# A change to a kernel

A Trainium2 kernel in Tile for eight cores. Each change is traced through the code before it is run; then its result is given, and at the end why.

## The inputs

From the reference program:

~~~python
kernel_name = 'mk_decoder_preln_d1_seqx_r8_6ad89b'
~~~

The reference program's inputs, by name, type and shape, before any split over the cores:

~~~text
x: bfloat16 [16, 128, 256]
ctx_2048: bfloat16 [16, 128, 256]
L0_attn_q_a_w: bfloat16 [256, 192]
L0_attn_q_a_ln_w: bfloat16 [192]
L0_attn_q_b_w: bfloat16 [192, 6144]
L0_attn_kv_a_w: bfloat16 [256, 128]
L0_attn_kv_a_ln_w: bfloat16 [64]
L0_attn_kv_b_w: bfloat16 [64, 8192]
L0_attn_o_w: bfloat16 [4096, 256]
L0_xattn_time_decay: bfloat16 [256]
L0_xattn_time_first: bfloat16 [256]
L0_ffn_Wr: bfloat16 [256, 8]
L0_ffn_Wg: bfloat16 [8, 256, 176]
L0_ffn_Wu: bfloat16 [8, 256, 176]
L0_ffn_Wd: bfloat16 [8, 176, 256]
L0_ffn_Sg: bfloat16 [256, 704]
L0_ffn_Su: bfloat16 [256, 704]
L0_ffn_Sd: bfloat16 [704, 256]
L0_ffn_Wsg: bfloat16 [256, 1]
~~~

## The kernel

This version passes the check below.

~~~python
import numpy as np
import ml_dtypes
from concourse import mybir
import concourse.bass as bass
F32 = mybir.dt.float32
BF16 = mybir.dt.bfloat16
ACT = mybir.ActivationFunctionType
ALU = mybir.AluOpType
AX = mybir.AxisListType
GROUPS = [list(range(8))]
NEG = -1.0e30
A8 = ("core_a", "core_b", "hbm")
def input_shard_spec():
    return {
        "x": (A8, None, None),
        "ctx_2048": (A8, None, None),
        "L0_attn_q_b_w": (None, A8),
        "L0_attn_kv_b_w": (None, A8),
        "L0_attn_o_w": (A8, None),
    }
def _tables():
    t = np.arange(128, dtype=np.float64)
    inv = 1.0 / 10000.0 ** (np.arange(0, 64, 2, dtype=np.float64) / 64)
    ang = t[:, None] * inv[None, :]
    cos, sin = np.cos(ang), np.sin(ang)
    f32 = np.concatenate([np.eye(128), cos, cos, -sin, sin], axis=1).astype(np.float32)
    bf = np.concatenate([np.eye(128), np.tile(cos.T, (4, 1)), np.tile(sin.T, (4, 1))], axis=1)
    sel = np.zeros((9, 17 * 128))
    for f in range(1408):
        sel[f // 176, f] = 0.5
    sel[8, 1408:2112] = 0.5
    return f32, bf.astype(ml_dtypes.bfloat16), sel.astype(ml_dtypes.bfloat16)
def kernel(tc, ins, outs):
    nc = tc.nc
    out = outs[0]
    g = lambda n: ins["L0_" + n][tuple(slice(None) for _ in ins["L0_" + n].shape)]
    tabf_np, tabb_np, sel_np = _tables()
    tabf_d = nc.inline_tensor(tabf_np, name="tabf")
    tabb_d = nc.inline_tensor(tabb_np, name="tabb")
    sel_d = nc.inline_tensor(sel_np, name="seltab")
    with (
        tc.sbuf_pool(name="w", bufs=1) as W,
        tc.sbuf_pool(name="s1", bufs=1) as S1,
        tc.sbuf_pool(name="s2", bufs=2) as S2,
        tc.sbuf_pool(name="s3", bufs=3) as S3,
        tc.sbuf_pool(name="s4", bufs=4) as S4,
        tc.psum_pool(name="psc", bufs=4) as PSC,
        tc.psum_pool(name="ppt", bufs=1) as PPT,
        tc.psum_pool(name="ppo", bufs=1) as PPO,
        tc.psum_pool(name="pmm", bufs=2) as PMM,
    ):
        def mmt(shape, dt=F32):
            return PMM.tile(shape, dt, tag="mm", name="mm")
        def sct(shape, dt=F32):
            return PSC.tile(shape, dt, tag="sc", name="sc")
        allR = W.tile([128, 8, 2, 4, 64], BF16, name="allR")
        allL = W.tile([128, 8, 2, 4, 64], BF16, name="allL")
        allV = W.tile([128, 8, 2, 256], BF16, name="allV")
        qaT = W.tile([128, 2, 2, 128], BF16, name="qaT")
        nc.vector.memset(allR[96:128], 0.0)
        nc.gpsimd.memset(allL[96:128, 0:4], 0.0)
        nc.vector.memset(allL[96:128, 4:8], 0.0)
        nc.vector.memset(qaT[96:128], 0.0)
        mhalf = W.tile([128, 4], F32, name="mhalf")
        nc.gpsimd.memset(mhalf[:], -0.5)
        one4 = W.tile([128, 4], F32, name="one4")
        nc.gpsimd.memset(one4[:], 1.0)
        warm_ = W.tile([128, 4], F32, name="warmpow")
        nc.gpsimd.tensor_tensor(out=warm_[:], in0=one4[:], in1=mhalf[:], op=ALU.pow)
        with tc.block(schedule_with_timeline_sim=True):
            qb = W.tile([96, 2, 768], BF16, name="qb")
            kvb = W.tile([64, 4, 256], BF16, name="kvb")
            ow = W.tile([128, 4, 256], BF16, name="ow")
            tabb = W.tile([128, 384], BF16, name="tabb")
            tabf = W.tile([128, 256], F32, name="tabf")
            xs = W.tile([128, 2, 256], BF16, name="xs")
            wa = W.tile([128, 2, 320], BF16, name="wa")
            nc.sync.dma_start(out=xs[:], in_=ins["x"][:, :, :].rearrange("b t c -> t b c"))
            nc.scalar.dma_start(out=tabb[:], in_=tabb_d[:, :])
            nc.sync.dma_start(out=qb[:], in_=g("attn_q_b_w").rearrange("(k p) n -> p k n", p=96))
            nc.scalar.dma_start(out=kvb[:], in_=g("attn_kv_b_w").rearrange("r (h n) -> r h n", h=4))
            nc.sync.dma_start(out=wa[:, :, 0:192], in_=g("attn_q_a_w").rearrange("(p k) n -> p k n", k=2))
            nc.scalar.dma_start(out=wa[:, :, 192:320], in_=g("attn_kv_a_w").rearrange("(p k) n -> p k n", k=2))
            nc.scalar.dma_start(out=ow[:], in_=g("attn_o_w").rearrange("(h p) n -> p h n", p=128))
            nc.sync.dma_start(out=tabf[:], in_=tabf_d[:, :])
            qln = W.tile([96, 2], BF16, name="qln")
            nc.sync.dma_start(out=qln[:], in_=g("attn_q_a_ln_w").rearrange("(k p) -> p k", p=96), allow_slow_non_contiguous=True)
            kln = W.tile([128, 64], BF16, name="kln")
            nc.scalar.dma_start(out=kln[:], in_=g("attn_kv_a_ln_w").unsqueeze(0).to_broadcast([128, 64]))
            cx = W.tile([128, 2, 256], BF16, name="cx")
            nc.sync.dma_start(out=cx[:], in_=ins["ctx_2048"][:, :, :].rearrange("b t c -> t b c"))
            tdb = W.tile([128, 2, 2], BF16, name="tdb")
            nc.scalar.dma_start(out=tdb[:, 0, :], in_=g("xattn_time_decay").rearrange("(p k) -> p k", k=2))
            nc.scalar.dma_start(out=tdb[:, 1, :], in_=g("xattn_time_first").rearrange("(p k) -> p k", k=2))
            wr = W.tile([128, 2, 9], BF16, name="wr")
            nc.sync.dma_start(out=wr[:, :, 0:8], in_=g("ffn_Wr").rearrange("(p k) n -> p k n", k=2), allow_slow_non_contiguous=True)
            nc.sync.dma_start(out=wr[:, :, 8:9], in_=g("ffn_Wsg").rearrange("(p k) n -> p k n", k=2), allow_slow_non_contiguous=True)
            sel = W.tile([128, 17, 128], BF16, name="sel")
            wg = W.tile([128, 2, 2176], BF16, name="wg")
            wu = W.tile([128, 2, 2176], BF16, name="wu")
            wd = W.tile([128, 17, 256], BF16, name="wd")
            def load_ffn(after):
                ds = []
                for (dst, rt, sh) in ((wg, "ffn_Wg", "ffn_Sg"), (wu, "ffn_Wu", "ffn_Su")):
                    for k in range(2):
                        ds.append(nc.sync.dma_start(
                            out=dst[:, k, 0:1408].rearrange("p (e f) -> p e f", e=8),
                            in_=g(rt).rearrange("e (p k) f -> k p e f", k=2)[k],
                        ))
                    ds.append(nc.sync.dma_start(out=dst[:, :, 1408:2112], in_=g(sh).rearrange("(p k) f -> p k f", k=2)))
                ds.append(nc.sync.dma_start(out=wd[:, 0:11, :], in_=g("ffn_Wd").rearrange("e f n -> (e f) n").rearrange("(j p) n -> p j n", p=128)))
                ds.append(nc.sync.dma_start(out=wd[:, 11:16, :], in_=g("ffn_Sd")[0:640, :].rearrange("(j p) n -> p j n", p=128)))
                ds.append(nc.sync.dma_start(out=wd[0:64, 16, :], in_=g("ffn_Sd")[640:704, :]))
                for d in ds:
                    tc.add_manual_dep(d.ins, after.ins.name, mybir.DependencyInfo(mybir.DependencyClass.Sync, mybir.DependencyReason.DATA), reason="weights after the exchange")
            identb = tabb[:, 0:128]
            cosT = tabb[:, 128:256]
            sinT = tabb[:, 256:384]
            identf = tabf[:, 0:128]
            cosK = tabf[:, 128:192]
            sinK = tabf[:, 192:256]
            def after(inst, dep):
                tc.add_manual_dep(inst.ins, dep.ins.name, mybir.DependencyInfo(mybir.DependencyClass.NoSync, mybir.DependencyReason.DATA), reason="order")
            def rsq(dst, src, eps, n, nm):
                tmp = S1.tile([128, 4], F32, name="rsqtmp" + nm)
                nc.gpsimd.tensor_scalar(out=tmp[:, 0:n], in0=src, scalar1=eps, scalar2=None, op0=ALU.add)
                return nc.gpsimd.tensor_tensor(out=dst, in0=tmp[:, 0:n], in1=mhalf[:, 0:n], op=ALU.pow)
            def layernorm(src, dst, nm):
                st = S1.tile([128, 6], F32, name="st_" + nm)
                nc.vector.bn_stats(out=st[:], in_=src)
                mv = S1.tile([128, 2], F32, name="mv_" + nm)
                nc.vector.bn_aggr(out=mv[:], in_=st[:])
                rs = S1.tile([128, 1], F32, name="rs_" + nm)
                rsq(rs[:], mv[:, 1:2], 1e-5, 1, nm)
                nmr = S1.tile([128, 1], F32, name="nmr_" + nm)
                nc.gpsimd.tensor_scalar(out=nmr[:], in0=mv[:, 0:1], scalar1=rs[:], scalar2=-1.0, op0=ALU.mult, op1=ALU.mult)
                nc.scalar.activation(dst, src, ACT.Identity, scale=rs[:], bias=nmr[:])
            def warm(src, n):
                pw_ = PPO.tile([128, 256], F32, tag="po", name="po")
                for _ in range(n):
                    nc.tensor.matmul(pw_[:], lhsT=identb, rhs=src, start=True, stop=True)
            CK = W.tile([128, 2, 65], BF16, name="CK")
            KT = W.tile([128, 2, 3, 128], BF16, name="KT")
            vT = W.tile([128, 2, 2, 128], F32, name="vT")
            qlnf = W.tile([96, 2], F32, name="qlnf")
            kd = W.tile([128, 2, 3, 2, 64], BF16, name="kdA")
            sc = W.tile([128, 2, 2], F32, name="sclA")
            ss = W.tile([128, 2, 2], F32, name="ssA")
            pqs = [None, None]
            def norm_x(b):
                st = W.tile([128, 6], F32, name="stA%d" % b)
                mv = W.tile([128, 2], F32, name="mvA%d" % b)
                rs = W.tile([128, 1], F32, name="rsA%d" % b)
                nc.vector.bn_stats(out=st[:], in_=xs[:, b, :])
                nc.vector.bn_aggr(out=mv[:], in_=st[:])
                rsq(rs[:], mv[:, 1:2], 1e-5, 1, "A%d" % b)
                xn = W.tile([128, 256], BF16, name="xnA%d" % b)
                nc.vector.tensor_scalar(out=xn[:], in0=xs[:, b, :], scalar1=mv[:, 0:1], scalar2=rs[:], op0=ALU.subtract, op1=ALU.mult)
                return xn
            def make_q(b, xn):
                pt = sct([128, 2, 128], BF16)
                for k in range(2):
                    nc.tensor.transpose(pt[:, k, :], xn[:, k::2], identb)
                xnT = W.tile([128, 2, 128], BF16, name="xnT%d" % b)
                nc.vector.tensor_copy(xnT[:], pt[:])
                pq = sct([128, 320])
                pqs[b] = pq
                for k in range(2):
                    nc.tensor.matmul(pq[:], lhsT=xnT[:, k, :], rhs=wa[:, k, :], start=(k == 0), stop=(k == 1))
                junk = S2.tile([128, 192], BF16, name="junk")
                nc.scalar.activation(junk[:], pq[:, 0:192], ACT.Square, scale=192.0 ** -0.5, accum_out=ss[:, b, 0:1])
                rsq(sc[:, b, 0:1], ss[:, b, 0:1], 1e-6, 1, "B%d" % b)
                junk = S2.tile([128, 192], BF16, name="junk")
                nc.scalar.activation(junk[:, 0:64], pq[:, 192:256], ACT.Square, scale=0.125, accum_out=ss[:, b, 1:2])
                if b == 0:
                    nc.vector.tensor_scalar(out=qlnf[:], in0=qln[:], scalar1=192.0 ** -0.5, scalar2=None, op0=ALU.mult)
                qa = W.tile([128, 192], BF16, name="qaA%d" % b)
                nc.scalar.activation(qa[:], pq[:, 0:192], ACT.Copy, scale=sc[:, b, 0:1])
                ptq = sct([96, 2, 128], BF16)
                for k in range(2):
                    nc.tensor.transpose(ptq[:, k, :], qa[:, 96 * k:96 * k + 96], identb)
                nc.scalar.activation(qaT[0:96, 0, b, :], ptq[:, 0, :], ACT.Copy, scale=qlnf[:, 0:1])
                return nc.vector.tensor_scalar(out=qaT[0:96, 1, b, :], in0=ptq[:, 1, :], scalar1=qlnf[:, 1:2], scalar2=None, op0=ALU.mult), xnT
            def make_k(b):
                pq = pqs[b]
                rsq(sc[:, b, 1:2], ss[:, b, 1:2], 1e-6, 1, "C%d" % b)
                r1 = S2.tile([128, 64], F32, name="r1")
                r2 = S2.tile([128, 64], F32, name="r2")
                nc.vector.tensor_tensor(out=r1[:], in0=pq[:, 256:320], in1=cosK, op=ALU.mult)
                nc.vector.tensor_tensor(out=r2[:, 0:32], in0=pq[:, 288:320], in1=sinK[:, 0:32], op=ALU.mult)
                nc.vector.tensor_tensor(out=r2[:, 32:64], in0=pq[:, 256:288], in1=sinK[:, 32:64], op=ALU.mult)
                nc.vector.tensor_tensor(out=kd[:, b, 1, 0, :], in0=r1[:], in1=r2[:], op=ALU.add)
                nc.vector.tensor_copy(kd[:, b, 2, 0, 0:32], kd[:, b, 1, 0, 32:64])
                nc.vector.tensor_scalar(out=kd[:, b, 2, 0, 32:64], in0=kd[:, b, 1, 0, 0:32], scalar1=-1.0, scalar2=None, op0=ALU.mult)
                nc.vector.scalar_tensor_tensor(out=kd[:, b, 0, 0, :], in0=pq[:, 192:256], scalar=sc[:, b, 1:2], in1=kln[:], op0=ALU.mult, op1=ALU.mult)
                nc.vector.tensor_copy(kd[:, b, :, 1, :], kd[:, b, :, 0, :])
                cp = nc.gpsimd.tensor_copy(CK[:, b, 0:64], kd[:, b, 0, 0, :])
                pt = PPT.tile([128, 3, 128], BF16, tag="pt", name="pt")
                for j in range(3):
                    nc.tensor.transpose(pt[:, j, :], kd[:, b, j, :, :].rearrange("p a d -> p (a d)"), identb)
                return nc.vector.tensor_copy(KT[:, b, :, :], pt[:]), cp
            xn0 = norm_x(0)
            mineR = W.tile([96, 2, 4, 64], BF16, name="mineR")
            mineL = W.tile([96, 2, 4, 64], BF16, name="mineL")
            mineV = W.tile([128, 2, 256], BF16, name="mineV")
            qT = W.tile([128, 4, 2, 96], BF16, name="qT")
            kvT = W.tile([128, 2, 4, 64], BF16, name="kvT")
            qb4 = qb[:].rearrange("p k (h n) -> p k h n", h=4)
            nc.vector.tensor_copy(mineR[:], qb4[:, :, :, 128:192])
            _, xnT0 = make_q(0, xn0)
            ps = sct([128, 4, 2, 96], BF16)
            for h in range(4):
                for k in range(2):
                    nc.tensor.transpose(ps[:, h, k, :], qb[:, k, h * 192:h * 192 + 128], identb[0:96, 0:96])
            nc.vector.tensor_copy(qT[:], ps[:])
            ps = sct([128, 2, 4, 64], BF16)
            for h in range(4):
                for v in range(2):
                    nc.tensor.transpose(ps[:, v, h, :], kvb[:, h, v * 128:v * 128 + 128], identb[0:64, 0:64])
            nc.vector.tensor_copy(kvT[:], ps[:])
            pw = mmt([96, 2, 4, 64])
            for h in range(4):
                for k in range(2):
                    nc.tensor.matmul(pw[:, k, h, :], lhsT=qT[:, h, k, :], rhs=kvT[:, 0, h, :], start=True, stop=True)
            nc.vector.tensor_copy(mineL[:], pw[:])
            pv = mmt([128, 2, 256])
            for h in range(4):
                r0 = 64 * (h % 2)
                nc.tensor.matmul(pv[r0:r0 + 64, h // 2, :], lhsT=kvT[:, 1, h, :], rhs=ow[:, h, :], start=True, stop=True)
            nc.scalar.copy(mineV[:], pv[:])
            fl = lambda t, p: t.rearrange(p)
            with tc.collective(replica_groups=GROUPS, shared_outs=[allR[:], allL[:], allV[:]], sems=3) as cc:
                sems = cc.sems
                incs = []
                for (dst, src, p, sem) in ((allR[0:96], mineR, "k h n", sems[0]), (allL[0:96], mineL, "k h n", sems[1]), (allV[:], mineV, "k n", sems[2])):
                    incs.append(cc.remote_dma_broadcast_einops(
                        dst.rearrange("p r %s -> p r (%s)" % (p, p)), src[:].rearrange("p %s -> p (%s)" % (p, p)),
                        remote_sem=sem, repeat="R p f -> S p R f"))
                for (dst, sem, inc) in zip((allR, allL, allV), sems, incs):
                    cc.wait_inc(sem, inc, acquire=[dst[:]])
            xn1 = norm_x(1)
            Qlat = W.tile([128, 2, 16, 128], BF16, name="Qlat")
            Qc = W.tile([128, 2, 16, 128], BF16, name="Qc")
            Qs = W.tile([128, 2, 16, 128], BF16, name="Qs")
            RC = W.tile([128, 2, 32], F32, name="RC")
            def proj(dst, src, b, gi):
                for i in range(4):
                    R, hp = 2 * gi + i // 2, i % 2
                    for k in range(2):
                        nc.tensor.matmul(
                            dst[:, i, :], lhsT=src[:, R, k, 2 * hp:2 * hp + 2, :].rearrange("p h n -> p (h n)"), rhs=qaT[:, k, b, :],
                            start=(k == 0), stop=(k == 1))
            def prj(b, gi):
                pX = sct([128, 4, 128])
                proj(pX, allR, b, gi)
                if gi % 2 or b:
                    src = S2.tile([128, 4, 128], BF16, name="X")
                    nc.scalar.copy(src[:], pX[:])
                else:
                    src = pX
                for (dst, tab) in ((Qc, cosT), (Qs, sinT)):
                    nc.vector.tensor_tensor(
                        out=dst[:, b, 4 * gi:4 * gi + 4, :], in0=src[:], in1=tab.unsqueeze(1).to_broadcast([128, 4, 128]), op=ALU.mult)
                pL = mmt([128, 4, 128])
                proj(pL, allL, b, gi)
                nc.scalar.copy(Qlat[:, b, 4 * gi:4 * gi + 4, :], pL[:])
            oT = W.tile([128, 2, 16, 128], BF16, name="oT")
            PTs, ons = {}, {}
            def scores(b, gi):
                sps = [sct([128, 4, 128]) for _ in range(2)]
                for j, Qx in enumerate((Qlat, Qc, Qs)):
                    for par in range(2):
                        r0 = 64 * par
                        nc.tensor.matmul(sps[par][:], lhsT=KT[r0:r0 + 64, b, j, :], rhs=Qx[r0:r0 + 64, b, 4 * gi:4 * gi + 4, :],
                                         start=(j == 0), stop=(j == 2))
                for par in range(2):
                    PT = S4.tile([128, 4, 128], BF16, name="PT")
                    nc.scalar.activation(PT[:], sps[par][:], ACT.Exp)
                    nc.gpsimd.affine_select(out=PT[:], in_=PT[:], pattern=[[0, 4], [1, 128]], base=0, channel_multiplier=-1, compare_op=ALU.is_ge, fill=0.0)
                    PTs[b, gi, par] = PT
            def pv_(b, gi):
                on = S3.tile([128, 4, 2, 64], BF16, name="on")
                ons[b, gi] = on
                for par in range(2):
                    PT = PTs[b, gi, par]
                    po = mmt([128, 4, 65])
                    for i in range(4):
                        nc.tensor.matmul(po[:, i, :], lhsT=PT[:, i, :], rhs=CK[:, b, :], start=True, stop=True)
                    rc = RC[:, b, gi * 8 + par * 4:gi * 8 + par * 4 + 4]
                    nc.vector.reciprocal(rc, po[:, :, 64])
                    nc.vector.tensor_tensor(out=on[:, :, par, :], in0=po[:, :, 0:64], in1=rc.unsqueeze(2).to_broadcast([128, 4, 64]), op=ALU.mult)
            def otr(b, gi):
                on = ons[b, gi]
                pt = PPT.tile([128, 4, 128], BF16, tag="pt", name="pt")
                for i in range(4):
                    nc.tensor.transpose(pt[:, i, :], on[:, i, :, :].rearrange("p a d -> p (a d)"), identb)
                if b == 0:
                    nc.vector.tensor_copy(oT[:, b, 4 * gi:4 * gi + 4, :], pt[:])
                else:
                    nc.scalar.copy(oT[:, b, 4 * gi:4 * gi + 4, :], pt[:])
            warm(xnT0[:].rearrange("p k t -> p (k t)"), 10)
            prj(0, 0)
            anchor_k, anchor_p = make_k(0)
            prj(0, 1)
            last, _ = make_q(1, xn1)
            load_ffn(last)
            anchor_k, anchor_p = make_k(1)
            nc.gpsimd.memset(CK[:, :, 64:65], 1.0)
            pt = sct([128, 2, 2, 128], BF16)
            for b in range(2):
                for k in range(2):
                    nc.tensor.transpose(pt[:, b, k, :], cx[:, b, k::2], identb)
            nc.scalar.copy(vT[:], pt[:])
            after(nc.gpsimd.memset(sel[:], 0.0), anchor_p)
            nc.scalar.dma_start(out=sel[0:9], in_=sel_d[:, :].rearrange("e (j f) -> e j f", j=17))
            after(nc.gpsimd.memset(wg[:, :, 2112:2176], 0.0), anchor_p)
            after(nc.gpsimd.memset(wu[:, :, 2112:2176], 0.0), anchor_p)
            after(nc.gpsimd.memset(wd[64:128, 16, :], 0.0), anchor_p)
            tdf = W.tile([128, 2, 2], F32, name="tdf")
            after(nc.vector.tensor_copy(tdf[:], tdb[:]), anchor_k)
            wrf = W.tile([128, 2, 9], F32, name="wrf")
            after(nc.vector.tensor_copy(wrf[:], wr[:]), anchor_k)
            wdec = W.tile([128, 2], F32, name="wdec")
            nc.scalar.activation(wdec[:], tdf[:, 0, :], ACT.Exp)
            nc.vector.tensor_scalar(out=wdec[:], in0=wdec[:], scalar1=-1.0, scalar2=None, op0=ALU.mult)
            xn2T = W.tile([128, 2, 2, 128], BF16, name="xn2T")
            x2 = W.tile([128, 2, 256], F32, name="x2")
            CT = W.tile([128, 2, 128], BF16, name="CT")
            C9s = [W.tile([128, 128], BF16, name="C9_%d" % b) for b in range(2)]
            for b in range(2):
                after(nc.gpsimd.memset(C9s[b][:], 0.0), anchor_p)
            def post(b):
                def bnk(shape, dt=F32):
                    if b == 0:
                        return PPO.tile(shape, dt, tag="po", name="po")
                    return PPT.tile(shape, dt, tag="pt", name="pt")
                pp = bnk([128, 256])
                for pr in range(16):
                    nc.tensor.matmul(pp[:], lhsT=oT[:, b, pr, :], rhs=allV[:, pr // 2, pr % 2, :], start=(pr == 0), stop=(pr == 15))
                x1 = S1.tile([128, 256], F32, name="x1_%d" % b)
                nc.vector.tensor_tensor(out=x1[:], in0=pp[:], in1=xs[:, b, :], op=ALU.add)
                kn = S1.tile([128, 256], F32, name="kn_%d" % b)
                layernorm(x1[:], kn[:], "x%d" % b)
                yield
                pk = bnk([128, 2, 128])
                for k in range(2):
                    nc.tensor.transpose(pk[:, k, :], kn[:, k::2], identf)
                kT = S1.tile([128, 2, 128], F32, name="kT_%d" % b)
                nc.scalar.copy(kT[:], pk[:])
                kU = S1.tile([128, 2, 128], F32, name="kU_%d" % b)
                for k in range(2):
                    nc.scalar.activation(kU[:, k, :], pk[:, k, :], ACT.Identity, bias=tdf[:, 1, k:k + 1])
                PP = S1.tile([128, 2, 129], F32, name="PP_%d" % b)
                AA = S1.tile([128, 2, 129], F32, name="AA_%d" % b)
                BB = S1.tile([128, 2, 129], F32, name="BB_%d" % b)
                after(nc.gpsimd.memset(PP[:, :, 0:1], -1e38), anchor_p)
                after(nc.gpsimd.memset(AA[:, :, 0:1], 0.0), anchor_p)
                after(nc.gpsimd.memset(BB[:, :, 0:1], 0.0), anchor_p)
                for k in range(2):
                    nc.vector.tensor_tensor_scan(out=PP[:, k, 1:129], data0=wdec[:, k:k + 1].to_broadcast([128, 128]), data1=pk[:, k, :], initial=-1e38, op0=ALU.add, op1=ALU.max)
                D = S1.tile([128, 4, 2, 128], F32, name="D_%d" % b)
                Q = S1.tile([128, 2, 128], F32, name="Q_%d" % b)
                prev, cur = PP[:, :, 0:128], PP[:, :, 1:129]
                for k in range(2):
                    nc.vector.scalar_tensor_tensor(out=D[:, 0, k, :], in0=PP[:, k, 0:128], scalar=wdec[:, k:k + 1], in1=PP[:, k, 1:129], op0=ALU.add, op1=ALU.subtract)
                nc.gpsimd.tensor_tensor(out=D[:, 1], in0=kT[:], in1=cur, op=ALU.subtract)
                yield
                E = S1.tile([128, 4, 2, 128], F32, name="E_%d" % b)
                nc.scalar.activation(E[:, 0:2], D[:, 0:2], ACT.Exp)
                nc.gpsimd.tensor_tensor(out=Q[:], in0=prev, in1=kU[:], op=ALU.subtract)
                nc.scalar.activation(D[:, 2], Q[:], ACT.Relu, scale=-1.0)
                nc.scalar.activation(D[:, 3], Q[:], ACT.Relu)
                nc.scalar.activation(E[:, 2:4], D[:, 2:4], ACT.Exp, scale=-1.0)
                AV = S1.tile([128, 2, 128], F32, name="AV_%d" % b)
                nc.gpsimd.tensor_tensor(out=AV[:], in0=E[:, 1], in1=vT[:, b], op=ALU.mult)
                n1 = D[:, 0]
                n2 = D[:, 1]
                d1 = D[:, 2]
                for k in range(2):
                    nc.vector.tensor_tensor_scan(out=BB[:, k, 1:129], data0=E[:, 0, k, :], data1=E[:, 1, k, :], initial=0.0, op0=ALU.mult, op1=ALU.add)
                nc.gpsimd.tensor_tensor(out=n2, in0=E[:, 3], in1=vT[:, b], op=ALU.mult)
                nc.vector.tensor_tensor(out=d1, in0=E[:, 2], in1=BB[:, :, 0:128], op=ALU.mult)
                nc.vector.tensor_tensor(out=d1, in0=d1, in1=E[:, 3], op=ALU.add)
                for k in range(2):
                    nc.vector.tensor_tensor_scan(out=AA[:, k, 1:129], data0=E[:, 0, k, :], data1=AV[:, k, :], initial=0.0, op0=ALU.mult, op1=ALU.add)
                nc.gpsimd.tensor_tensor(out=n1, in0=E[:, 2], in1=AA[:, :, 0:128], op=ALU.mult)
                nc.gpsimd.tensor_tensor(out=n1, in0=n1, in1=n2, op=ALU.add)
                y = D[:, 3]
                for k in range(2):
                    nc.vector.reciprocal(d1[:, k], d1[:, k])
                nc.vector.tensor_tensor(out=y, in0=n1, in1=d1, op=ALU.mult)
                yield
                py = bnk([128, 128, 2])
                for k in range(2):
                    nc.tensor.transpose(py[:, :, k], y[:, k, :], identf)
                nc.vector.tensor_tensor(out=x2[:, b, :], in0=py.rearrange("p c k -> p (c k)"), in1=x1[:], op=ALU.add)
                xn2 = S1.tile([128, 256], F32, name="xn2_%d" % b)
                layernorm(x2[:, b, :], xn2, "f%d" % b)
                pt = bnk([128, 2, 128])
                for k in range(2):
                    nc.tensor.transpose(pt[:, k, :], xn2[:, k::2], identf)
                xf = S1.tile([128, 2, 128], F32, name="xf_%d" % b)
                nc.scalar.copy(xf[:], pt[:])
                nc.gpsimd.tensor_copy(xn2T[:, :, b, :], xf[:])
                pr_ = bnk([128, 9])
                for k in range(2):
                    nc.tensor.matmul(pr_[:], lhsT=xf[:, k, :], rhs=wrf[:, k, :], start=(k == 0), stop=(k == 1))
                lg = pr_
                m8 = S1.tile([128, 8], F32, name="m8_%d" % b)
                nc.vector.max(out=m8[:], in_=lg[:, 0:8])
                C9 = C9s[b]
                nmx = S1.tile([128, 1], F32, name="nmx_%d" % b)
                nc.vector.tensor_scalar(out=nmx[:], in0=m8[:, 0:1], scalar1=-1.0, scalar2=None, op0=ALU.mult)
                ex = S1.tile([128, 8], F32, name="ex_%d" % b)
                sm = S1.tile([128, 2], F32, name="sm_%d" % b)
                nc.scalar.activation(ex[:], lg[:, 0:8], ACT.Exp, bias=nmx[:], accum_out=sm[:, 0:1])
                nc.scalar.activation(sm[:, 1:2], lg[:, 8:9], ACT.Tanh, scale=0.5)
                nc.gpsimd.tensor_scalar(out=C9[:, 8:9], in0=sm[:, 1:2], scalar1=0.5, scalar2=0.5, op0=ALU.mult, op1=ALU.add)
                msk = S1.tile([128, 8], F32, name="msk_%d" % b)
                nc.vector.tensor_scalar(out=msk[:], in0=lg[:, 0:8], scalar1=m8[:, 1:2], scalar2=None, op0=ALU.is_ge)
                rcp = S1.tile([128, 1], F32, name="rcp_%d" % b)
                nc.vector.reciprocal(rcp[:], sm[:, 0:1])
                nc.vector.scalar_tensor_tensor(out=C9[:, 0:8], in0=ex[:], scalar=rcp[:], in1=msk[:], op0=ALU.mult, op1=ALU.mult)
                pt = bnk([128, 128], BF16)
                nc.tensor.transpose(pt[:], C9[:], identb)
                nc.scalar.copy(CT[:, b, :], pt[:])
                yield
            def exact_attention(b):
                mask = S1.tile([128, 4, 2, 128], F32, name="D_%d" % b)[:, 0, 0, :]
                nc.gpsimd.memset(mask, 0.0)
                nc.gpsimd.affine_select(out=mask, in_=mask, pattern=[[-1, 128]], base=0, channel_multiplier=1, compare_op=ALU.is_ge, fill=NEG)
                def bank():
                    if b == 0:
                        return PPO.tile([128, 4, 128], BF16, tag="po", name="po")
                    return PPT.tile([128, 4, 128], BF16, tag="pt", name="pt")
                with tc.For_i(0, 16, 4) as g4:
                    on = S3.tile([128, 4, 2, 64], BF16, name="on")
                    Qg = [S3.tile([128, 4, 128], BF16, name=n) for n in ("th", "gs", "cm")]
                    for (q, Qx) in zip(Qg, (Qlat, Qc, Qs)):
                        nc.vector.tensor_copy(q[:], Qx[:, b, bass.ds(g4, 4), :])
                    for par in range(2):
                        r0 = 64 * par
                        sq = sct([128, 4, 128])
                        for i in range(4):
                            for j in range(3):
                                nc.tensor.matmul(sq[:, i, :], lhsT=Qg[j][r0:r0 + 64, i, :],
                                                 rhs=KT[r0:r0 + 64, b, j, :], start=(j == 0), stop=(j == 2))
                        sm = S1.tile([128, 4, 2, 128], F32, name="E_%d" % b).rearrange("p a c t -> p (a c t)")[:, 0:512].rearrange("p (a t) -> p a t", a=4)
                        nc.vector.tensor_tensor(out=sm, in0=sq[:], in1=mask.unsqueeze(1).to_broadcast([128, 4, 128]), op=ALU.add)
                        mx = S1.tile([128, 4], F32, name="mx")
                        nc.vector.reduce_max(out=mx[:], in_=sm, axis=AX.X)
                        nc.vector.tensor_scalar(out=mx[:], in0=mx[:], scalar1=-1.0, scalar2=None, op0=ALU.mult)
                        P = S2.tile([128, 4, 128], BF16, name="X")
                        for i in range(4):
                            nc.scalar.activation(P[:, i, :], sm[:, i, :], ACT.Exp, bias=mx[:, i:i + 1])
                        pt = bank()
                        for i in range(4):
                            nc.tensor.transpose(pt[:, i, :], P[:, i, :], identb)
                        PT = S4.tile([128, 4, 128], BF16, name="PT")
                        nc.vector.tensor_copy(PT[:], pt[:])
                        po = mmt([128, 4, 65])
                        for i in range(4):
                            nc.tensor.matmul(po[:, i, :], lhsT=PT[:, i, :], rhs=CK[:, b, :], start=True, stop=True)
                        rc = S1.tile([128, 4], F32, name="mx")
                        nc.vector.reciprocal(rc[:], po[:, :, 64])
                        nc.vector.tensor_tensor(out=on[:, :, par, :], in0=po[:, :, 0:64], in1=rc[:].unsqueeze(2).to_broadcast([128, 4, 64]), op=ALU.mult)
                    pt = bank()
                    for i in range(4):
                        nc.tensor.transpose(pt[:, i, :], on[:, i, :, :].rearrange("p a d -> p (a d)"), identb)
                    nc.vector.tensor_copy(oT[:, b, bass.ds(g4, 4), :], pt[:])
            badi = W.tile([1, 2], mybir.dt.int32, name="badi")
            def sums_unsafe(b):
                fc = S1.tile([128, 32], F32, name="fc_%d" % b)
                fl = S1.tile([128, 1], F32, name="fl_%d" % b)
                nc.vector.tensor_scalar(out=fc[:], in0=RC[:, b, :], scalar1=1e-20, scalar2=1e20, op0=ALU.max, op1=ALU.min)
                nc.vector.tensor_tensor(out=fc[:], in0=fc[:], in1=RC[:, b, :], op=ALU.not_equal)
                nc.vector.reduce_max(out=fl[:], in_=fc[:], axis=AX.X)
                pf = mmt([1, 1])
                nc.tensor.matmul(pf[:], lhsT=fl[:], rhs=one4[:, 0:1], start=True, stop=True)
                nc.vector.tensor_copy(badi[0:1, b:b + 1], pf[:])
            def redo_if(b):
                bad = nc.values_load(badi[0:1, b:b + 1], min_val=0, max_val=128)
                with tc.If(bad > 0):
                    exact_attention(b)
                    for _ in post(b):
                        pass
                    ffn(b, loop=True)
            hT = W.tile([128, 17, 2, 128], BF16, name="hT")
            fin = W.tile([128, 2, 256], BF16, name="fin")
            allO = [W.tile([128, 8, 256], BF16, name="allO%d" % b) for b in range(2)]
            def ffn(b, loop=False):
                pd = mmt([128, 256])
                def cols(t, a, n):
                    return t[:, bass.ds(a, n)] if loop else t[:, a:a + n]
                def tiles(t, a, n):
                    return t[:, bass.ds(a, n), b, :] if loop else t[:, a:a + n, b, :]
                def up(j0, m):
                    pg, pu, pc = sct([128, 4, 128]), sct([128, 4, 128]), mmt([128, 4, 128])
                    for (dst, w_) in ((pg, wg), (pu, wu)):
                        for i in range(m):
                            j = j0 + i
                            for k in range(2):
                                nc.tensor.matmul(dst[:, i, :], lhsT=cols(w_[:, k, :], 128 * j, 128), rhs=xn2T[:, k, b, :], start=(k == 0), stop=(k == 1))
                    for i in range(m):
                        nc.tensor.matmul(pc[:, i, :], lhsT=cols(sel[:].rearrange("p j f -> p (j f)"), 128 * (j0 + i), 128), rhs=CT[:, b, :], start=True, stop=True)
                    th = S3.tile([128, 4, 128], BF16, name="th")
                    nc.scalar.activation(th[:, 0:m], pg[:, 0:m], ACT.Tanh, scale=0.5)
                    gs = S3.tile([128, 4, 128], BF16, name="gs")
                    nc.scalar.copy(gs[:, 0:m], pg[:, 0:m])
                    cm = S3.tile([128, 4, 128], BF16, name="cm")
                    nc.scalar.copy(cm[:, 0:m], pc[:, 0:m])
                    gu = S3.tile([128, 4, 128], BF16, name="gu")
                    nc.vector.scalar_tensor_tensor(out=gu[:, 0:m], in0=th[:, 0:m], scalar=1.0, in1=pu[:, 0:m], op0=ALU.add, op1=ALU.mult)
                    gc = S3.tile([128, 4, 128], BF16, name="gc")
                    if b == 0:
                        nc.gpsimd.tensor_tensor(out=gc[:, 0:m], in0=gs[:, 0:m], in1=cm[:, 0:m], op=ALU.mult)
                        nc.vector.tensor_tensor(out=tiles(hT, j0, m), in0=gu[:, 0:m], in1=gc[:, 0:m], op=ALU.mult)
                    else:
                        nc.vector.tensor_tensor(out=gc[:, 0:m], in0=gs[:, 0:m], in1=gu[:, 0:m], op=ALU.mult)
                        nc.vector.tensor_tensor(out=tiles(hT, j0, m), in0=gc[:, 0:m], in1=cm[:, 0:m], op=ALU.mult)
                def down(j0):
                    for j in range(j0, min(j0 + 4, 17)):
                        nc.tensor.matmul(pd[:], lhsT=hT[:, j, b, :], rhs=wd[:, j, :], start=(j == 0), stop=(j == 16))
                if loop:
                    with tc.For_i(0, 16, 4) as j0:
                        up(j0, 4)
                    up(16, 1)
                    for j0 in range(0, 17, 4):
                        down(j0)
                else:
                    up(0, 4)
                    for j0 in range(4, 17, 4):
                        up(j0, min(4, 17 - j0))
                        down(j0 - 4)
                    down(16)
                nc.vector.tensor_tensor(out=fin[:, b, :], in0=pd[:], in1=x2[:, b, :], op=ALU.add)
            def send(b):
                with tc.collective(replica_groups=GROUPS, shared_outs=[allO[b][:]], sems=1) as cc:
                    (so,) = cc.sems
                    io = cc.remote_dma_broadcast_einops(allO[b][:], fin[:, b, :], remote_sem=so, repeat="R p f -> S p R f")
                    cc.wait_inc(so, io, acquire=[allO[b][:]])
                nc.sync.dma_start(out=out[:, :, :].rearrange("(r b) t c -> b t r c", r=8)[b], in_=allO[b][:])
            def att(b, s):
                if s < 4:
                    scores(b, s)
                if s < 2:
                    prj(b, s + 2)
                if 0 <= s - 1 < 4:
                    pv_(b, s - 1)
                if 0 <= s - 2:
                    otr(b, s - 2)
            p0, p1 = post(0), post(1)
            for s in range(6):
                att(0, s)
            next(p0)
            prj(1, 0)
            prj(1, 1)
            att(1, 0)
            att(1, 1)
            att(1, 2)
            att(1, 3)
            att(1, 4)
            att(1, 5)
            next(p0)
            next(p0)
            next(p0)
            next(p1)
            next(p1)
            next(p1)
            next(p1)
            ffn(0)
            sums_unsafe(0)
            sums_unsafe(1)
            redo_if(0)
            send(0)
            ffn(1)
            redo_if(1)
            send(1)
~~~

## The check

Each version is built for the chip and then run in the instruction-level simulator with its race detector on. The run must end, and the outputs must be finite and agree with the reference within bounds. A version can fail by a data race, a semaphore race, a deadlock, NaN or inf, wrong values, a read of memory that it has not written, or a refusal by the build. The simulator fills memory that was never written with NaN and refuses most reads of bytes that still belong to an earlier tile. Tile gives a tile its slot at its first write; tiles of one tag take their slots in the order in which the code first writes them, while other ready work may be reordered; a deadlock over slots is found when the kernel is built. The race detector takes semaphore waits and drains, with what follows from them, as order. Queue order serves between TensorE's matmuls and transposes, except in the row-tile case below; on another engine it does not order a compute instruction's write after an earlier compute instruction's read, whatever the distance. It also counts as data races, when nothing orders them, two engines on one PSUM bank and 32-partition quadrant, reads included; two matmuls from different row tiles of one tiling mode into one bank and quadrant; and two Pool instructions in which different Q7 cores both read or both write the same 16 partitions, the cores being counted from each operand's start partition. A wait on an engine's compute instruction covers its earlier compute instructions. Most reads of SBUF or PSUM bytes last written under another tensor's name are refused, padding included.

## Change 1, to the kernel above

~~~diff
--- before.py
+++ after.py
@@ -140,6 +140,7 @@
                 for _ in range(n):
                     nc.tensor.matmul(pw_[:], lhsT=identb, rhs=src, start=True, stop=True)
             CK = W.tile([128, 2, 65], BF16, name="CK")
+            nc.gpsimd.memset(CK[:, :, 64:65], 1.0)
             KT = W.tile([128, 2, 3, 128], BF16, name="KT")
             vT = W.tile([128, 2, 2, 128], F32, name="vT")
             qlnf = W.tile([96, 2], F32, name="qlnf")
@@ -207,7 +208,6 @@
             kvT = W.tile([128, 2, 4, 64], BF16, name="kvT")
             qb4 = qb[:].rearrange("p k (h n) -> p k h n", h=4)
             nc.vector.tensor_copy(mineR[:], qb4[:, :, :, 128:192])
-            _, xnT0 = make_q(0, xn0)
             ps = sct([128, 4, 2, 96], BF16)
             for h in range(4):
                 for k in range(2):
@@ -238,6 +238,7 @@
                         remote_sem=sem, repeat="R p f -> S p R f"))
                 for (dst, sem, inc) in zip((allR, allL, allV), sems, incs):
                     cc.wait_inc(sem, inc, acquire=[dst[:]])
+            _, xnT0 = make_q(0, xn0)
             xn1 = norm_x(1)
             Qlat = W.tile([128, 2, 16, 128], BF16, name="Qlat")
             Qc = W.tile([128, 2, 16, 128], BF16, name="Qc")
@@ -302,33 +303,9 @@
             prj(0, 0)
             anchor_k, anchor_p = make_k(0)
             prj(0, 1)
-            last, _ = make_q(1, xn1)
-            load_ffn(last)
-            anchor_k, anchor_p = make_k(1)
-            nc.gpsimd.memset(CK[:, :, 64:65], 1.0)
-            pt = sct([128, 2, 2, 128], BF16)
-            for b in range(2):
-                for k in range(2):
-                    nc.tensor.transpose(pt[:, b, k, :], cx[:, b, k::2], identb)
-            nc.scalar.copy(vT[:], pt[:])
-            after(nc.gpsimd.memset(sel[:], 0.0), anchor_p)
-            nc.scalar.dma_start(out=sel[0:9], in_=sel_d[:, :].rearrange("e (j f) -> e j f", j=17))
-            after(nc.gpsimd.memset(wg[:, :, 2112:2176], 0.0), anchor_p)
-            after(nc.gpsimd.memset(wu[:, :, 2112:2176], 0.0), anchor_p)
-            after(nc.gpsimd.memset(wd[64:128, 16, :], 0.0), anchor_p)
-            tdf = W.tile([128, 2, 2], F32, name="tdf")
-            after(nc.vector.tensor_copy(tdf[:], tdb[:]), anchor_k)
-            wrf = W.tile([128, 2, 9], F32, name="wrf")
-            after(nc.vector.tensor_copy(wrf[:], wr[:]), anchor_k)
-            wdec = W.tile([128, 2], F32, name="wdec")
-            nc.scalar.activation(wdec[:], tdf[:, 0, :], ACT.Exp)
-            nc.vector.tensor_scalar(out=wdec[:], in0=wdec[:], scalar1=-1.0, scalar2=None, op0=ALU.mult)
             xn2T = W.tile([128, 2, 2, 128], BF16, name="xn2T")
             x2 = W.tile([128, 2, 256], F32, name="x2")
             CT = W.tile([128, 2, 128], BF16, name="CT")
-            C9s = [W.tile([128, 128], BF16, name="C9_%d" % b) for b in range(2)]
-            for b in range(2):
-                after(nc.gpsimd.memset(C9s[b][:], 0.0), anchor_p)
             def post(b):
                 def bnk(shape, dt=F32):
                     if b == 0:
@@ -550,7 +527,32 @@
                 if 0 <= s - 2:
                     otr(b, s - 2)
             p0, p1 = post(0), post(1)
-            for s in range(6):
+            for s in range(2):
+                att(0, s)
+            last, _ = make_q(1, xn1)
+            load_ffn(last)
+            anchor_k, anchor_p = make_k(1)
+            pt = sct([128, 2, 2, 128], BF16)
+            for b in range(2):
+                for k in range(2):
+                    nc.tensor.transpose(pt[:, b, k, :], cx[:, b, k::2], identb)
+            nc.scalar.copy(vT[:], pt[:])
+            after(nc.gpsimd.memset(sel[:], 0.0), anchor_p)
+            nc.scalar.dma_start(out=sel[0:9], in_=sel_d[:, :].rearrange("e (j f) -> e j f", j=17))
+            after(nc.gpsimd.memset(wg[:, :, 2112:2176], 0.0), anchor_p)
+            after(nc.gpsimd.memset(wu[:, :, 2112:2176], 0.0), anchor_p)
+            after(nc.gpsimd.memset(wd[64:128, 16, :], 0.0), anchor_p)
+            tdf = W.tile([128, 2, 2], F32, name="tdf")
+            after(nc.vector.tensor_copy(tdf[:], tdb[:]), anchor_k)
+            wrf = W.tile([128, 2, 9], F32, name="wrf")
+            after(nc.vector.tensor_copy(wrf[:], wr[:]), anchor_k)
+            wdec = W.tile([128, 2], F32, name="wdec")
+            nc.scalar.activation(wdec[:], tdf[:, 0, :], ACT.Exp)
+            nc.vector.tensor_scalar(out=wdec[:], in0=wdec[:], scalar1=-1.0, scalar2=None, op0=ALU.mult)
+            C9s = [W.tile([128, 128], BF16, name="C9_%d" % b) for b in range(2)]
+            for b in range(2):
+                after(nc.gpsimd.memset(C9s[b][:], 0.0), anchor_p)
+            for s in range(2, 6):
                 att(0, s)
             next(p0)
             prj(1, 0)
~~~

### Trace

1. The diff in order.
 - Hunk 1: `nc.gpsimd.memset(CK[:, :, 64:65], 1.0)` moves up to just after the `CK` tile is made.
 - Hunks 2 and 3: `make_q(0, xn0)` moves from before the `ps` transposes to after the collective. It takes three `sc` PSUM tiles and writes `qaT`, `ss`, `sc`, `qlnf`.
 - Hunk 4: `make_q(1)`, `load_ffn`, `make_k(1)`, the `cx` transposes, the memsets of `sel`, `wg`, `wu`, `wd` and `C9s`, and `tdf`, `wrf`, `wdec` leave the place before `post`.
 - Hunk 5: those lines return between `att(0, 1)` and `att(0, 2)`; the loop is split into `range(2)` and `range(2, 6)`.

2. Names. Does `post` need `wdec`, `tdf`, `wrf` or `C9s` before they exist? `p0, p1 = post(0), post(1)` only builds generators, and the first `next(p0)` follows the whole `range(2, 6)` loop. All of them are bound by then. `anchor_p` exists from `make_k(0)` and is rebound by `make_k(1)` before any memset uses it. `xnT0` is bound before `warm(...)`. Names hold.

3. The `CK` column. `att(0, 1)` calls `pv_(0, 0)`, whose matmul has `rhs=CK[:, b, :]`, 65 columns. With the memset in its old position among the moved lines, column 64 would have been unwritten there. The memset now precedes everything. Columns 0:64 for b=0 come from `make_k(0)`, which runs before `att`. The two writes touch disjoint columns, and both Pool operands start at partition 0, so each Q7 core keeps its own partitions.

4. Operands of the early attention.
 - `scores(0, 0)` reads `KT[r0:r0+64, 0, j, :]` from `make_k(0)`, and `Qlat/Qc/Qs[:, 0, 0:4]` from `prj(0, 0)`.
 - `scores(0, 1)` reads columns 4:8 from `prj(0, 1)`, which stays before.
 - `prj(0, 2)` and `prj(0, 3)` read `qaT[:, k, 0, :]`: rows 0:96 from `make_q(0)`, rows 96:128 from the opening memset.
 Nothing for b=1 is read in steps 0 and 1. `prj(1, 0)` follows `make_q(1)`, and `att(1, 0)` follows `make_k(1)`.

5. `sc` slots, four of them. First writes now run: `ps`, `ps`, pt, `pq0`, `ptq`, pX(0,0), pX(0,1), two `sps`, pX(0,2), two `sps`, pX(0,3), pt, `pq1`, `ptq`, then the `cx` pt. `pq0` lives until `make_k(0)`, with only `ptq` and the first pX necessarily after it; three slots rotate meanwhile. The first `sps` cannot write until `KT` exists, by which time the readers of `pq0` need no further slot. `pq1` lives across `ptq` alone, since `make_k(1)` takes its tile from `PPT`. No cycle forms.

6. The other tags. `pt` of `PPT` goes `make_k(0)`, `make_k(1)`, `otr(0, 0)` in `att(0, 2)`, each evacuated by a copy. `mm` goes `pw`, `pv`, four pL, then two `po` of `pv_(0, 0)`, two slots each with a reader. `PT` has four slots: two from each of `scores(0, 0)` and `scores(0, 1)`, and `pv_(0, 0)` frees two before `att(0, 2)` asks again. These counts fit.

7. PSUM sharing. Do the row tiles at 0 and 64 in `scores` meet in one bank? `sps[0]` and `sps[1]` are separate tiles, and every reuse follows an evacuation by another engine. The Trainium skill's PSUM page makes `first_mm` clear the bank's bits in the quadrants written; every group starts and finishes before the next starts in its bank, or owns the bank. The move changes none of that.

8. The collective. Does `make_q(0)` after `cc.wait_inc` break a dependency of the broadcast? The sources `mineR`, `mineL`, `mineV` derive from `qb`, `kvb` and `ow` only, not from `qaT`. `norm_x(1)` already put Pool work in this position. The three semaphores and their increments are untouched; at most batch 0 is delayed.

9. Weights. `load_ffn(last)` makes the DMAs wait for batch 1's `qaT` write, which waits on none of those weights. Memset columns 2112:2176 and DMA columns 0:2112 are disjoint. `sel` is zeroed and then overwritten in rows 0:9, a tracked overlap. Is `wd[64:128, 16, :]`, a Pool write starting at 64, a risk beside `affine_select` on `PT`? The bytes differ, and nothing on Pool rewrites those `wd` bytes, but the Q7 cores are counted from each operand's start partition, so the two writes still need an order between them. Consumers are in `ffn`, later in code.

10. Space and forecast. No tile is added or enlarged. The riskiest new access is `CK[:, 0, 64]` in `pv_(0, 0)`, closed by the moved memset line. A slot cycle was the other candidate, and the order in step 5 closes it. The forecast is a pass, with a small remainder for schedule effects among Pool instructions.

Verdict before the run: it passes the check (chance of passing: 84 in 100).

### Result

The version passed the check.

## Why change 1 passed

A near version read memory that it had not written, or went out of bounds:

~~~text
concourse.bass_interp.WorkerFailure: Worker process crashed during simulation: 1 (exit code 1), 2 (exit code 1), 3 (exit code 1), 4 (exit code 1), 5 (exit code 1), 6 (exit code 1), 7 (exit code 1), 8 (exit code 1)
Worker 1 raised RuntimeError: Attempt to read data for sbuf tensor CK_167 (id: 29) accessed memory that's partially uninitialized
(The other workers' errors are in this exception's `raised`, and on stderr.)
~~~

From that version to this one:

~~~diff
--- before.py
+++ after.py
@@ -141,4 +141,5 @@
                     nc.tensor.matmul(pw_[:], lhsT=identb, rhs=src, start=True, stop=True)
             CK = W.tile([128, 2, 65], BF16, name="CK")
+            nc.gpsimd.memset(CK[:, :, 64:65], 1.0)
             KT = W.tile([128, 2, 3, 128], BF16, name="KT")
             vT = W.tile([128, 2, 2, 128], F32, name="vT")
@@ -532,5 +533,4 @@
             load_ffn(last)
             anchor_k, anchor_p = make_k(1)
-            nc.gpsimd.memset(CK[:, :, 64:65], 1.0)
             pt = sct([128, 2, 2, 128], BF16)
             for b in range(2):
~~~

The likeliest place to break was column 64 of `CK`. `pv_(0, 0)` now runs inside `att(0, 1)`, before `make_q(1)` and `make_k(1)`, and its matmul takes `rhs=CK[:, b, :]`, all 65 columns. `make_k(0)` writes only `CK[:, b, 0:64]`; the ones column comes from `nc.gpsimd.memset(CK[:, :, 64:65], 1.0)` alone.

In the near version that memset stood after `make_k(1)`, so in code order the read of column 64 preceded its only writer. Tile derives its waits from accesses already traced, so a later write cannot feed an earlier read. The message names `CK_167` as "partially uninitialized", which fits 64 of 65 columns written; it does not name the reading instruction, but in code order the only read of `CK` before that memset is the matmul of `pv_(0, 0)`. The two versions differ only in the memset's place. With it directly after the tile is made, the read has a writer for every column.

In the kernel before the change the memset was late too, but it still preceded every `att` call, which protected it. The deciding rule, that unwritten memory may as a rule not be read, comes from the check and the message.

On a chip. No chip run of this version is shown, and a pass in the simulator leaves that open.

The trace in hindsight. The forecast was right. Step 3 decided it: it found the read in `att(0, 1)` and the fault the old memset position would have caused there. Step 6's "four pL, then two `po` of `pv_(0, 0)`" holds: in `att(0, 1)` `prj(0, 3)` precedes `pv_(0, 0)`, which gives four pL in all. Its "`PT` has four slots" also holds: two tiles from each of two `scores` calls. Step 5 argued from the order of first writes; the build and run settle that no deadlock arose here. The pass also agrees with step 8 on the delayed `make_q(0)` after the collective.

To carry over. When a consumer is moved ahead of a setup block, list every column it reads and check that each has its writer earlier in the code, including constant columns filled by a separate memset.
